# A change to a kernel

A Trainium2 kernel in Tile for eight cores. Each change is traced through the code before it is run; then its result is given, and at the end why.

## The inputs

From the reference program:

~~~python
kernel_name = 'mk_seq_preln_d1_jaxref_r8_db6601'
~~~

The reference program's inputs, by name, type and shape, before any split over the cores:

~~~text
L0_attn_resid: bfloat16 [4, 512, 512]
L0_attn_Wq: bfloat16 [512, 512]
L0_attn_Wk: bfloat16 [512, 128]
L0_attn_Wv: bfloat16 [512, 128]
L0_attn_Wo: bfloat16 [512, 512]
L0_ffn_W_gate: bfloat16 [1376, 512]
L0_ffn_W_up: bfloat16 [1376, 512]
L0_ffn_W_down: bfloat16 [512, 1376]
~~~

## The kernel

This version passes the check below.

~~~python
import math
import ml_dtypes
import numpy as np
import concourse.bass as bass
from concourse import mybir
ACT = mybir.ActivationFunctionType
ALU = mybir.AluOpType
AX = mybir.AxisListType
BF = mybir.dt.bfloat16
F32 = mybir.dt.float32
NEG = -1.0e30
GROUPS = [list(range(8))]
FT = [128] * 10 + [96]
T_COS, T_SIN, T_CQ, T_MN = 0, 256, 512, 768
T_W = 896
SAFE = 1.0e30
C_ID, C_S, C_RM, C_K1, C_COS, C_SIN = 0, 128, 640, 644, 645, 1157
C_A, C_W = 645, 1669
def input_shard_spec():
    every = ("core_a", "core_b", "hbm")
    return {
        "L0_attn_resid": (("core_a", "core_b"), None, None),
        "L0_ffn_W_gate": (every, None),
        "L0_ffn_W_up": (every, None),
        "L0_ffn_W_down": (every, None),
    }
def _rope_tables(pos):
    theta, factor, hi, lo, l0 = 500000.0, 32.0, 4.0, 1.0, 1024
    f32 = np.float32
    idx = np.arange(0, 16, 2, dtype=f32) / f32(16)
    freq = (f32(1.0 / (2.0 * math.pi)) * np.power(f32(theta), -idx)).astype(f32)
    scaled = np.where(freq < f32(lo / l0), freq / f32(factor), freq)
    smooth = np.clip((f32(l0) * freq - f32(lo)) / f32(hi - lo), 0.0, 1.0).astype(f32)
    fsm = (1.0 - smooth) * (freq / f32(factor)) + smooth * freq
    mid = (freq >= f32(lo / l0)) & (freq <= f32(hi / l0))
    freq = np.where(mid, fsm, scaled).astype(f32)
    phase = (f32(2.0 * math.pi) * pos.astype(f32)[:, None] * freq[None, :]).astype(f32)
    emb = np.concatenate([phase, phase], axis=-1)
    return np.cos(emb), np.sin(emb)
def _shift(pos):
    return np.where(pos == 0, 0.0, np.where(pos < 16, 15.0, np.where(pos < 64, 35.0, 50.0)))
def _tables():
    t = np.zeros((2, 128, T_W), np.float32)
    m = np.zeros((2, 128, 256), np.float32)
    for h in range(2):
        i = np.arange(256)
        pos = 128 * (i // 64) + 64 * h + i % 64
        cos, sin = _rope_tables(pos)
        t[h, :, T_COS : T_COS + 256] = np.tile(cos.T, (8, 1))
        t[h, :, T_SIN : T_SIN + 256] = np.tile(sin.T, (8, 1))
        t[h, 16::32, T_CQ : T_CQ + 256] = -4.0 * _shift(pos)
        p, q = np.arange(128)[:, None], np.arange(128)[None, :] % 64
        m[h] = np.where(np.arange(256)[None, :] <= pos[0:128, None], 0.0, NEG)
        t[h, :, T_MN : T_MN + 128] = np.where(p <= 64 * h + q, 3.0e38, 0.0)
    c = np.zeros((128, C_W), np.float32)
    c[:, C_ID : C_ID + 128] = np.eye(128)
    rot = np.zeros((128, 128), np.float32)
    for g in range(8):
        for d in range(8):
            rot[16 * g + d + 8, 16 * g + d] = -1.0
            rot[16 * g + d, 16 * g + d + 8] = 1.0
    for s in range(2):
        sel = np.zeros((128, 128), np.float32)
        for g in range(s, 8, 2):
            for d in range(16):
                sel[16 * g + d, 32 * (g // 2) + d] = 1.0
        c[:, C_S + 256 * s : C_S + 256 * s + 128] = sel
        c[:, C_S + 256 * s + 128 : C_S + 256 * s + 256] = rot @ sel
    for gi in range(4):
        c[32 * gi : 32 * gi + 32, C_RM + gi] = 1.0
    c[16::32, C_K1] = 1.0
    cos, sin = _rope_tables(np.arange(512))
    c[:, C_COS : C_COS + 512] = np.tile(cos.T, (8, 1))
    c[:, C_SIN : C_SIN + 512] = np.tile(sin.T, (8, 1))
    return tuple(a.astype(ml_dtypes.bfloat16) for a in (t, c, m))
def kernel(tc, ins, outs):
    nc = tc.nc
    x = ins["L0_attn_resid"]
    wq, wk, wv, wo = (ins["L0_attn_W" + n] for n in "qkvo")
    wg, wu, wd = (ins["L0_ffn_W_" + n] for n in ("gate", "up", "down"))
    out = outs[0]
    tab_np, con_np, msk_np = _tables()
    tab_d = nc.inline_tensor(tab_np, name="rope_and_masks")
    con_d = nc.inline_tensor(con_np, name="constants")
    msk_d = nc.inline_tensor(msk_np, name="causal_mask")
    with (
        tc.sbuf_pool(name="sb", bufs=1) as sb,
        tc.sbuf_pool(name="wk2", bufs=2) as w2,
        tc.sbuf_pool(name="wk4", bufs=4) as w4,
        tc.sbuf_pool(name="wp", bufs=6) as wp,
        tc.psum_pool(name="psc", bufs=1) as psc,
        tc.psum_pool(name="ps2", bufs=2) as ps2,
        tc.psum_pool(name="psm", bufs=3) as psm,
    ):
        xt = sb.tile([128, 4, 512], BF, name="xt")
        con = sb.tile([128, C_W], BF, name="con")
        wq_s = sb.tile([128, 4, 512], BF, name="wq_s")
        wk_s = sb.tile([128, 4, 128], BF, name="wk_s")
        wv_s = sb.tile([128, 4, 128], BF, name="wv_s")
        wo_s = sb.tile([128, 4, 512], BF, name="wo_s")
        wgn = sb.tile([128, 2, 2, 512], BF, name="wgn")
        wdn = sb.tile([64, 1376], BF, name="wdn")
        tab = sb.tile([128, T_W], BF, name="tab")
        xo = sb.tile([128, 2, 512], BF, name="xo")
        nhalf = sb.tile([128, 4], F32, name="nhalf")
        nc.gpsimd.memset(nhalf[:], -0.5)
        warm = sb.tile([128, 512], BF, name="warm")
        nc.vector.memset(warm[:], 0.0)
        nc.sync.dma_start(out=xt[:, 0, :], in_=x[0, 0:128, :])
        nc.scalar.dma_start(out=xt[:, 1, :], in_=x[0, 128:256, :])
        nc.sync.dma_start(out=wk_s[:], in_=wk.rearrange("(p k) n -> p k n", p=128))
        nc.sync.dma_start(out=con[:, 0:C_A], in_=con_d[:, 0:C_A])
        nc.scalar.dma_start(out=wq_s[:], in_=wq.rearrange("(p k) n -> p k n", p=128))
        nc.scalar.dma_start(out=con[:, C_A:], in_=con_d[:, C_A:])
        nc.sync.dma_start(out=xt[:, 2:4, :], in_=x[0, 256:512, :].rearrange("(j p) d -> p j d", p=128))
        nc.scalar.dma_start(out=wgn[:, 0, 0, :], in_=wg[0:128, :])
        nc.scalar.dma_start(out=wgn[0:44, 0, 1, :], in_=wg[128:172, :])
        h = nc.sync.snap(nc.sync.partition_id() % 2)
        nc.sync.dma_start(out=tab[:], in_=tab_d[bass.ds(h, 1)].rearrange("o p w -> (o p) w"))
        nc.sync.dma_start(out=wgn[:, 1, 0, :], in_=wu[0:128, :])
        nc.sync.dma_start(out=wgn[0:44, 1, 1, :], in_=wu[128:172, :])
        nc.sync.dma_start(out=wdn[:], in_=wd[:, :])
        nc.sync.dma_start(out=wv_s[:], in_=wv.rearrange("(p k) n -> p k n", p=128))
        for jj in range(2):
            nc.sync.dma_start(
                out=xo[64 * jj : 64 * jj + 64, :, :],
                in_=x.rearrange("o (t jj two p) d -> two jj p (o t) d", two=2, p=64, jj=2)[bass.ds(h, 1), jj].rearrange(
                    "o p t d -> (o p) t d"
                ),
            )
        nc.sync.dma_start(out=wo_s[:], in_=wo.rearrange("(k p) n -> p k n", p=128))
        msk = sb.tile([128, 256], BF, name="msk")
        nc.sync.dma_start(out=msk[:], in_=msk_d[bass.ds(h, 1)].rearrange("o p w -> (o p) w"))
        ident = con[:, C_ID : C_ID + 128]
        def warmup(n):
            pw = psc.tile([128, 512], F32, name="cx")
            for _ in range(n):
                nc.tensor.matmul(pw[:], lhsT=warm[:, 0:128], rhs=warm[:], start=True, stop=True)
        vaug = sb.tile([128, 4, 8, 17], BF, name="vaug")
        nc.gpsimd.memset(vaug[:], 1.0)
        mine = sb.tile([128, 2080], BF, name="mine")
        nc.gpsimd.memset(mine[96:128, 2016:2080], 0.0)
        wall = sb.tile([128, 8, 2080], BF, name="wall")
        left = sb.tile([128, 2, 4, 8, 44], BF, name="left")
        pd, pl = [], []
        for i in range(4):
            if i < 2:
                t_ = sb.tile([128, 2, 4, 128], BF, name=f"pl{i}")
                nc.vector.memset(t_[:, :, :, 0:64], 0.0)
                pl.append(t_)
            t_ = sb.tile([128, 4, 256], BF, name=f"pd{i}")
            nc.vector.memset(t_[:, :, 0:64], 0.0)
            pd.append(t_)
        rmask = sb.tile([128, 5], F32, name="rmask")
        class Norm:
            def __init__(self, srcs, dsts):
                self.srcs, self.dsts, self.n = srcs, dsts, len(srcs)
                self.st = w4.tile([128, 2, 6], F32, name="st")
                self.mv = w4.tile([128, 2, 2], F32, name="mv")
                self.rs = w4.tile([128, 2], F32, name="rs")
            def stats(self, i):
                nc.vector.bn_stats(out=self.st[:, i, :], in_=self.srcs[i])
                nc.vector.bn_aggr(out=self.mv[:, i, :], in_=self.st[:, i, :])
            def power(self):
                n = self.n
                nc.vector.tensor_scalar(
                    out=self.rs[:, 0:n], in0=self.mv[:, 0:n, 1], scalar1=1e-5, scalar2=None, op0=ALU.add
                )
                nc.gpsimd.tensor_tensor(out=self.rs[:, 0:n], in0=self.rs[:, 0:n], in1=nhalf[:, 0:n], op=ALU.pow)
            def apply(self, pool=0):
                for i in reversed(range(self.n)):
                    (nc.gpsimd if i < pool else nc.vector).tensor_scalar(
                        out=self.dsts[i],
                        in0=self.srcs[i],
                        scalar1=self.mv[:, i, 0:1],
                        scalar2=self.rs[:, i : i + 1],
                        op0=ALU.subtract,
                        op1=ALU.mult,
                    )
        xT = sb.tile([128, 4, 4, 128], BF, name="xT")
        qa = sb.tile([128, 2, 2, 4, 128], BF, name="qa")
        kz = sb.tile([128, 4, 2, 256], BF, name="kz")
        kps = [sb.tile([128, 2, 256], BF, name=f"kp{t}") for t in range(2)]
        wq_v = sb.tile([128, 4, 4, 128], BF, name="wq_v")
        class Half:
            def __init__(self, t):
                self.t = t
                self.xn = w2.tile([128, 2, 512], BF, name="xn")
                self.ln = Norm([xt[:, 2 * t, :], xt[:, 2 * t + 1, :]], [self.xn[:, 0, :], self.xn[:, 1, :]])
            def transpose(self, i, copy):
                pt = psm.tile([128, 4, 128], BF, name="mm")
                for k in range(4):
                    nc.tensor.transpose(pt[:, k, :], self.xn[:, i, :].rearrange("p (c k) -> p k c", k=4)[:, k], ident)
                copy(out=xT[:, :, 2 * self.t + i, :], in_=pt[:])
            def kproj(self):
                self.pk = psm.tile([128, 256], F32, name="mm")
                for k in range(4):
                    nc.tensor.matmul(
                        self.pk[:],
                        lhsT=wk_s[:, k, :],
                        rhs=xT[:, k, 2 * self.t : 2 * self.t + 2, :].rearrange("p j q -> p (j q)"),
                        start=k == 0,
                        stop=k == 3,
                    )
            def kab(self):
                self.ab = w2.tile([128, 2, 256], BF, name="abk")
                for r, o in ((0, C_COS + 256 * self.t), (1, C_SIN + 256 * self.t)):
                    nc.vector.tensor_tensor(out=self.ab[:, r], in0=self.pk[:], in1=con[:, o : o + 256], op=ALU.mult)
            def selk(self):
                pp = psm.tile([128, 2, 256], F32, name="mm")
                for s in range(2):
                    for r in range(2):
                        o = C_S + 256 * s + 128 * r
                        nc.tensor.matmul(
                            pp[:, s, :], lhsT=con[:, o : o + 128], rhs=self.ab[:, r], start=r == 0, stop=r == 1
                        )
                nc.scalar.activation(out=kps[self.t][:], in_=pp[:], func=ACT.Identity, bias=rmask[:, 4:5], scale=1.0)
            def kzs(self, gi, eng=nc.vector):
                eng.tensor_scalar(
                    out=kz[:, gi],
                    in0=kps[0][:],
                    scalar1=rmask[:, gi : gi + 1],
                    scalar2=None,
                    op0=ALU.mult,
                )
            def qproj(self):
                self.pq = psm.tile([128, 4, 128], F32, name="mm")
                for hh in range(4):
                    for k in range(4):
                        nc.tensor.matmul(
                            self.pq[:, hh, :],
                            lhsT=wq_v[:, k, hh],
                            rhs=xT[:, k, 2 * self.t : 2 * self.t + 2, bass.ds(hq, 64)],
                            start=k == 0,
                            stop=k == 3,
                        )
                self.qraw = w2.tile([128, 4, 128], BF, name="qraw")
                nc.scalar.copy(out=self.qraw[:], in_=self.pq[:])
            def qab_(self, eng=nc.vector):
                self.qab = w2.tile([128, 2, 4, 128], BF, name="abq")
                for r, o in ((0, T_COS + 128 * self.t), (1, T_SIN + 128 * self.t)):
                    eng.tensor_tensor(
                        out=self.qab[:, r],
                        in0=self.qraw[:],
                        in1=tab[:, o : o + 128].unsqueeze(1).broadcast_to([128, 4, 128]),
                        op=ALU.mult,
                    )
            def selq(self):
                self.ps = []
                for s in range(2):
                    ps = psm.tile([128, 4, 128], F32, name="mm")
                    for r in range(2):
                        o = C_S + 256 * s + 128 * r
                        nc.tensor.matmul(
                            ps.rearrange("p a q -> p (a q)"),
                            lhsT=con[:, o : o + 128],
                            rhs=self.qab[:, r].rearrange("p a q -> p (a q)"),
                            start=r == 0,
                            stop=r == 1,
                        )
                    self.ps.append(ps)
            def qas(self, s):
                o = T_CQ + 128 * self.t
                nc.vector.tensor_tensor(
                    out=qa[:, self.t, s],
                    in0=self.ps[s][:],
                    in1=tab[:, o : o + 128].unsqueeze(1).broadcast_to([128, 4, 128]),
                    op=ALU.add,
                )
            def vproj(self):
                t = self.t
                pv = psm.tile([128, 2, 128], F32, name="mm")
                for i in range(2):
                    for k in range(4):
                        nc.tensor.matmul(
                            pv[:, i, :], lhsT=xT[:, k, 2 * t + i, :], rhs=wv_s[:, k, :], start=k == 0, stop=k == 3
                        )
                return lambda: nc.scalar.copy(
                    out=vaug[:, 2 * t : 2 * t + 2].rearrange("p j g e -> p (j g) e")[:, :, 0:16],
                    in_=pv.rearrange("p j (g d) -> p (j g) d", g=8),
                )
        def weights_gu(i, copy):
            pa = ps2.tile([128, 4, 256], BF, name="sc")
            for k in range(4):
                nc.tensor.transpose(pa[:, k, 0:128], wgn[:, i, 0, 128 * k : 128 * k + 128], ident)
            for k in range(4):
                nc.tensor.transpose(pa[:, k, 128:172], wgn[0:44, i, 1, 128 * k : 128 * k + 128], ident[0:44, 0:44])
            return lambda: copy(
                out=mine[:, 688 * i : 688 * i + 688].rearrange("p (k f) -> p k f", k=4), in_=pa[:, :, 0:172]
            )
        dstd = mine[:, 1376:2080].rearrange("p (i d) -> p i d", i=11)
        wdv = wdn.rearrange("p (r f) -> p r f", r=8)
        stg = sb.tile([64, 352], BF, name="stg")
        def weights_dn():
            pa = psm.tile([128, 11, 64], BF, name="mm")
            for i in range(11):
                src = wdv[:, i, 0:128] if i < 8 else stg[:, 128 * (i - 8) : min(128 * (i - 7), 352)]
                nc.tensor.transpose(pa[0 : FT[i], i, :], src, ident[0:64, 0:64])
            def evac():
                nc.scalar.mul(out=dstd[:, 0:10, :], in_=pa[:, 0:10], mul=0.5)
                nc.scalar.mul(out=dstd[0:96, 10, :], in_=pa[0:96, 10], mul=0.5)
            return evac
        def gather():
            with tc.collective(replica_groups=GROUPS, shared_outs=[wall[:]], sems=1) as cc:
                inc = cc.remote_dma_broadcast_einops(wall[:], mine[:], remote_sem=cc.sems[0], repeat="R p f -> S p R f")
                yield
                cc.wait_inc(cc.sems[0], inc, acquire=[wall[:]])
            for w in range(2):
                nc.gpsimd.tensor_copy(
                    out=left[:, w],
                    in_=wall[:, :, 688 * w : 688 * w + 688].rearrange("p r (k f) -> p k r f", k=4)[:, :, :, 128:172],
                )
        ctxn = sb.tile([128, 2, 512], BF, name="ctxn")
        rng = sb.tile([128, 2, 4, 16], F32, name="rng")
        state = {"pd": 0}
        state.update(cx=None, raw=[], ready=[])
        def mask():
            work = state["raw"].pop(0)
            pt = work[-1]
            nc.vector.tensor_tensor(
                out=pt[:, :, 64:192],
                in0=pt[:, :, 64:192],
                in1=tab[:, T_MN : T_MN + 128].unsqueeze(1).broadcast_to([128, 4, 128]),
                op=ALU.min,
            )
            state["ready"].append(work)
        def context():
            t, s, gi, ptiles, pt = state["ready"].pop(0)
            g = 2 * gi + s
            if gi == 0:
                state["cx"] = psc.tile([128, 16, 17], F32, name="cx")
            cx = state["cx"]
            for hh in range(4):
                for kb, p in enumerate(ptiles):
                    nc.tensor.matmul(
                        cx[:, 4 * gi + hh, :],
                        lhsT=p[:, hh, :],
                        rhs=vaug[:, kb, g, :],
                        start=kb == 0,
                        stop=kb == len(ptiles) - 1,
                    )
            if gi < 3:
                return
            den, rc = rng[:, 0, 2 * t + s], rng[:, 1, 2 * t + s]
            nc.vector.tensor_scalar(out=den, in0=cx[:, :, 16], scalar1=1e-37, scalar2=None, op0=ALU.max)
            nc.vector.reciprocal(out=rc, in_=den)
            nc.vector.tensor_tensor(
                out=ctxn[:, t, :].rearrange("p (gi s e) -> p gi s e", gi=4, s=2)[:, :, s, :].rearrange(
                    "p gi (hh d) -> p gi hh d", hh=4
                ),
                in0=cx[:, :, 0:16].rearrange("p (gi hh) d -> p gi hh d", gi=4),
                in1=rc.rearrange("p (gi hh) -> p gi hh", gi=4).unsqueeze(3).broadcast_to([128, 4, 4, 16]),
                op=ALU.mult,
            )
        def flush(lag=0):
            while len(state["raw"]) > (lag > 0):
                mask()
            while len(state["raw"]) + len(state["ready"]) > lag:
                context()
        def step(s, gi):
            ptiles = []
            k0, k1 = kz[:, gi, s, 0:128], kz[:, gi, s, 128:256]
            sd = ps2.tile([128, 3, 256], F32, name="sc")
            for i, (kk, q0) in enumerate(((k1, 64), (k0, 0), (k0, 64))):
                nc.tensor.matmul(sd[:, i], lhsT=kk, rhs=qa[:, 0, s, :, q0 : q0 + 64], start=True, stop=True)
            pt = pd[state["pd"] % 4]
            state["pd"] += 1
            nc.scalar.activation(
                out=pt[:, :, 64:256].rearrange("p h (b q) -> p b h q", b=3),
                in_=sd.rearrange("p b (h q) -> p b h q", h=4),
                func=ACT.Exp,
                scale=0.25,
            )
            ptiles += [pt[:, :, 128:256], pt[:, :, 0:128]]
            state["raw"].append((0, s, gi, ptiles, pt))
            flush(2)
        def pair(s, gp):
            p = []
            for kb in range(4):
                q0 = 64 if kb == 3 else 0
                sc = ps2.tile([128, 2, 512], F32, name="sc")
                scv = sc[:, :, 0 : 4 * (128 - q0)]
                for j in range(2):
                    r = 32 * (2 * gp + j)
                    nc.tensor.matmul(
                        scv[:, j],
                        lhsT=kps[kb // 2][r : r + 32, s, 128 * (kb % 2) : 128 * (kb % 2) + 128],
                        rhs=qa[r : r + 32, 1, s, :, q0:128],
                        start=True,
                        stop=True,
                    )
                if kb == 3:
                    pt = pl[gp]
                else:
                    pt = wp.tile([128, 2, 4, 128], BF, name="p")
                nc.scalar.activation(
                    out=pt[:, :, :, q0:128],
                    in_=scv.rearrange("p j (h q) -> p j h q", h=4),
                    func=ACT.Exp,
                    scale=0.25,
                )
                p.append(pt)
                if kb >= 2:
                    v = pt[:, :, :, q0 : q0 + 64].rearrange("p j h q -> p (j h) q")
                    nc.vector.tensor_tensor(
                        out=v,
                        in0=v,
                        in1=tab[:, T_MN : T_MN + 64].unsqueeze(1).broadcast_to([128, 8, 64]),
                        op=ALU.min,
                    )
                if kb < 3:
                    yield
            for j in range(2):
                state["ready"].append((1, s, 2 * gp + j, [t_[:, j] for t_ in p], None))
            yield
        y = sb.tile([128, 2, 512], BF, name="y")
        recv = sb.tile([128, 2, 8, 512], BF, name="recv")
        def tail(t, again=False):
            ctxT = w2.tile([128, 4, 128], BF, name="ctxT")
            pt = psm.tile([128, 4, 128], BF, name="mm")
            for k in range(4):
                nc.tensor.transpose(pt[:, k, :], ctxn[:, t, 128 * k : 128 * k + 128], ident)
            nc.vector.tensor_copy(out=ctxT[:], in_=pt[:])
            yield
            po = psm.tile([128, 512], F32, name="mm")
            nc.tensor.matmul(po[:], lhsT=ident, rhs=xo[:, t, :], start=True, stop=False)
            for k in range(4):
                nc.tensor.matmul(po[:], lhsT=ctxT[:, k, :], rhs=wo_s[:, k, :], start=False, stop=k == 3)
            x1 = w2.tile([128, 512], F32, name="x1")
            x2 = w2.tile([128, 512], BF, name="x2")
            ln = Norm([po[:]], [x2[:]])
            ln.stats(0)
            ln.power()
            nc.scalar.copy(out=x1[:], in_=po[:])
            ln.apply()
            yield
            x2T = w2.tile([128, 4, 128], BF, name="x2T")
            pt = psm.tile([128, 4, 128], BF, name="mm")
            for k in range(4):
                nc.tensor.transpose(pt[:, k, :], x2[:, 128 * k : 128 * k + 128], ident)
            nc.vector.tensor_copy(out=x2T[:], in_=pt[:])
            yield
            hT = w2.tile([128, 11, 128], BF, name="hT")
            py = psm.tile([128, 512], F32, name="mm")
            def down(i0, i1):
                for i in range(i0, i1):
                    m = FT[i]
                    nc.tensor.matmul(
                        py[:],
                        lhsT=hT[0:m, i, :],
                        rhs=wall[0:m, :, 1376 + 64 * i : 1376 + 64 * i + 64],
                        start=i == 0,
                        stop=i == 10,
                    )
            groups = ((0, 2), (2, 4), (4, 6), (6, 8), (8, 10), (10, 11))
            for n_, (i0, i1) in enumerate(groups):
                m, n = FT[i0], i1 - i0
                if t or n_ >= 3:
                    pgu = ps2.tile([128, 2, 2, 128], F32, name="sc")
                else:
                    pgu = psm.tile([128, 2, 2, 128], F32, name="mm")
                th = w2.tile([128, 2, 128], BF, name="th")
                ga = w2.tile([128, 2, 128], BF, name="ga")
                for w in range(2):
                    for i in range(i0, i1):
                        for k in range(4):
                            if i < 8:
                                lt = wall[:, i, 688 * w + 172 * k : 688 * w + 172 * k + 128]
                            else:
                                lt = left[:, w, k].rearrange("p r f -> p (r f)")[:, 128 * (i - 8) : 128 * (i - 8) + FT[i]]
                            nc.tensor.matmul(
                                pgu[0:m, w, i - i0, :], lhsT=lt, rhs=x2T[:, k, :], start=k == 0, stop=k == 3
                            )
                    if w == 0:
                        nc.scalar.activation(out=th[0:m, 0:n], in_=pgu[0:m, 0, 0:n], func=ACT.Tanh, scale=0.5)
                        nc.vector.scalar_tensor_tensor(
                            out=ga[0:m, 0:n],
                            in0=th[0:m, 0:n],
                            scalar=1.0,
                            in1=pgu[0:m, 0, 0:n],
                            op0=ALU.add,
                            op1=ALU.mult,
                        )
                    else:
                        nc.vector.tensor_tensor(
                            out=hT[0:m, i0:i1, :], in0=ga[0:m, 0:n], in1=pgu[0:m, 1, 0:n], op=ALU.mult
                        )
                    yield
                if n_:
                    down(*groups[n_ - 1])
                    yield
            down(*groups[-1])
            yield
            nc.vector.tensor_tensor(out=y[:, t, :], in0=py[:], in1=x1[:], op=ALU.add)
            with tc.collective(replica_groups=GROUPS, shared_outs=[recv[:, t]], sems=1) as cc:
                inc = cc.remote_dma_broadcast_einops(
                    recv[:, t], y[:, t, :], remote_sem=cc.sems[0], repeat="R p f -> S p R f"
                )
                cc.wait_inc(cc.sems[0], inc, acquire=[recv[:, t]])
            ov = out.rearrange("b (t jj h p) d -> t jj h p b d", t=2, jj=2, h=2)
            for jj in range(2):
                for hh in range(2):
                    (nc.gpsimd if again else nc.sync).dma_start(
                        out=ov[t, jj, hh],
                        in_=recv[64 * jj : 64 * jj + 64, t].rearrange("p (b h) d -> h p b d", h=2)[hh],
                    )
        def drive(gen, n):
            for _ in range(n):
                next(gen, None)
        t0, t1 = tail(0), tail(1)
        E = mybir.EngineType
        pcopy = nc.gpsimd.tensor_copy
        h0, h1 = Half(0), Half(1)
        with tc.manual_schedule(engines={E.PE, E.DVE, E.Activation, E.Pool}):
            hq = nc.tensor.snap(64 * (nc.tensor.partition_id() % 2))
            warmup(11)
            h0.ln.stats(0)
            h0.ln.stats(1)
            h0.ln.power()
            h0.ln.apply()
            nc.vector.tensor_copy(out=rmask[:], in_=con[:, C_RM : C_RM + 5])
            for k in range(4):
                (pcopy if k % 2 else nc.scalar.copy)(
                    out=wq_v[:, k].rearrange("p hh (g e) -> p hh g e", g=8),
                    in_=wq_s[:, k, :].rearrange("p (g hh e) -> p hh g e", g=8, hh=4),
                )
            h0.transpose(0, nc.scalar.copy)
            h0.transpose(1, nc.vector.tensor_copy)
            warmup(1)
            h0.kproj()
            h0.qproj()
            h0.kab()
            pcopy(out=stg.rearrange("p (r f) -> p r f", r=8), in_=wdv[:, :, 128:172])
            h1.ln.stats(0)
            e0 = weights_gu(0, nc.scalar.copy)
            h0.selk()
            h0.qab_()
            e0()
            h1.ln.stats(1)
            h1.ln.power()
            e1 = weights_gu(1, nc.scalar.copy)
            h0.selq()
            h0.kzs(0)
            e1()
            h0.qas(0)
            dn = weights_dn()
            dn()
            step(0, 0)
            ga = gather()
            next(ga)
            h0.kzs(1)
            v0 = h0.vproj()
            v0()
            h0.kzs(2)
            h1.ln.apply(1)
            step(0, 1)
            h1.transpose(1, nc.scalar.copy)
            h0.kzs(3)
            step(0, 2)
            h0.qas(1)
            step(0, 3)
            h1.transpose(0, nc.vector.tensor_copy)
            step(1, 0)
            h1.kproj()
            step(1, 1)
            h1.kab()
            h1.qproj()
            step(1, 2)
            h1.selk()
            step(1, 3)
            h1.qab_()
            v1 = h1.vproj()
            flush()
            v1()
            h1.selq()
            h1.qas(0)
            drive(t0, 1)
            p0, p1, p2, p3 = pair(0, 0), pair(0, 1), pair(1, 0), pair(1, 1)
            drive(p0, 2)
            drive(t0, 1)
            h1.qas(1)
            drive(p0, 1)
            next(ga, None)
            drive(p0, 1)
            drive(t0, 1)
            drive(p1, 1)
            flush()
            for p_, f in ((p1, 1), (p1, 1), (p1, 1), (p2, 2), (p2, 1), (p2, 1), (p2, 1), (p3, 1), (p3, 0), (p3, 0), (p3, 0)):
                drive(t0, f)
                drive(p_, 1)
                if p_ is not p1:
                    flush()
            drive(t0, 1)
            flush()
            drive(t0, 2)
            drive(t1, 1)
            drive(t0, 1)
            drive(t1, 1)
            drive(t0, 6)
            drive(t1, 1)
        drive(t0, 99)
        okp = sb.tile([128, 129], F32, name="okp")
        ok = sb.tile([128, 16], BF, name="ok")
        oks = sb.tile([128, 8, 16], BF, name="oks")
        nc.gpsimd.memset(ok[:], 1.0)
        nc.vector.tensor_scalar(
            out=okp[:, 0:128], in0=rng.rearrange("p c a b -> p (c a b)"), scalar1=SAFE, scalar2=None, op0=ALU.is_le
        )
        nc.vector.tensor_reduce(out=ok[:, 0:1], in_=okp[:, 0:128], axis=AX.X, op=ALU.min)
        with tc.collective(replica_groups=GROUPS, shared_outs=[oks[:]], sems=1) as cc:
            inc = cc.remote_dma_broadcast_einops(oks[:], ok[:], remote_sem=cc.sems[0], repeat="R p f -> S p R f")
            cc.wait_inc(cc.sems[0], inc, acquire=[oks[:]])
        drive(t1, 4)
        nc.vector.tensor_reduce(out=okp[:, 128:129], in_=oks.rearrange("p r f -> p (r f)"), axis=AX.X, op=ALU.min)
        one = sb.tile([128, 1], F32, name="one")
        nc.vector.memset(one[:], 1.0)
        pc = psc.tile([128, 16, 17], F32, name="cx")
        nc.tensor.matmul(pc[0:1, 0, 0:1], lhsT=okp[:, 128:129], rhs=one[:], start=True, stop=True)
        flag = sb.tile([1, 1], mybir.dt.int32, name="flag")
        nc.vector.tensor_scalar(out=flag[:], in0=pc[0:1, 0, 0:1], scalar1=127.5, scalar2=None, op0=ALU.is_lt)
        drive(t1, 99)
        def true_max():
            ident32 = sb.tile([128, 128], F32, name="ident32")
            nc.vector.tensor_copy(out=ident32[:], in_=ident)
            dm = sb.tile([128, 4, 32], F32, name="dm")
            nc.vector.memset(dm[:], 0.0)
            for t in range(2):
                n = 256 * (t + 1)
                for s in range(2):
                    for hh in range(4):
                        for gi in range(4):
                            ps = psm.tile([128, 512], F32, name="mm")
                            r = slice(32 * gi, 32 * gi + 32)
                            for i in range(t + 1):
                                nc.tensor.matmul(
                                    ps[:, 256 * i : 256 * i + 256],
                                    lhsT=qa[r, t, s, hh, :],
                                    rhs=kps[i][r, s, :],
                                    start=True,
                                    stop=i < t,
                                )
                            nc.tensor.matmul(ps[:, n - 256 : n], lhsT=ident, rhs=msk[:], start=False, stop=True)
                            nc.vector.tensor_reduce(
                                out=dm[:, gi, 16:17], in_=ps[:, 0:n], axis=AX.X, op=ALU.max, negate=True
                            )
                        pt = psm.tile([128, 128], F32, name="mm")
                        nc.tensor.transpose(pt[:], dm.rearrange("p g e -> p (g e)"), ident32[:])
                        nc.vector.tensor_tensor(
                            out=qa[:, t, s, hh, :], in0=qa[:, t, s, hh, :], in1=pt[:], op=ALU.add
                        )
        bad = nc.values_load(flag[:], engines=(E.PE, E.DVE, E.Activation, E.Pool))
        with tc.If(bad != 0):
            true_max()
            for t in range(2):
                for i in range(8):
                    if t == 0:
                        step(i // 4, i % 4)
                    elif i % 2 == 0:
                        drive(pair(i // 4, i % 4 // 2), 9)
                        flush()
                flush()
                drive(tail(t, True), 99)
~~~

## The check

Each version is built for the chip and then run in the instruction-level simulator with its race detector on. The run must end, and the outputs must be finite and agree with the reference within bounds. A version can fail by a data race, a semaphore race, a deadlock, NaN or inf, wrong values, a read of memory that it has not written, or a refusal by the build. The simulator fills memory that was never written with NaN and refuses most reads of bytes that still belong to an earlier tile. Tile gives a tile its slot at its first write; tiles of one tag take their slots in the order in which the code first writes them, while other ready work may be reordered; a deadlock over slots is found when the kernel is built.

## Change 1, to the kernel above

~~~diff
--- before.py
+++ after.py
@@ -455,7 +455,7 @@
             groups = ((0, 2), (2, 4), (4, 6), (6, 8), (8, 10), (10, 11))
             for n_, (i0, i1) in enumerate(groups):
                 m, n = FT[i0], i1 - i0
-                if t or n_ >= 3:
+                if t or n_ >= 4:
                     pgu = ps2.tile([128, 2, 2, 128], F32, name="sc")
                 else:
                     pgu = psm.tile([128, 2, 2, 128], F32, name="mm")
@@ -585,19 +585,21 @@
             drive(t0, 1)
             drive(p1, 1)
             flush()
-            for p_, f in ((p1, 1), (p1, 1), (p1, 1), (p2, 2), (p2, 1), (p2, 1), (p2, 1), (p3, 1), (p3, 0), (p3, 0), (p3, 0)):
-                drive(t0, f)
-                drive(p_, 1)
-                if p_ is not p1:
+            order = "a1a1a1a2Fa1a2a2a3Fa3aaa3aaFaab"
+            for c in order:
+                if c == "a":
+                    drive(t0, 1)
+                elif c == "F":
                     flush()
-            drive(t0, 1)
-            flush()
-            drive(t0, 2)
-            drive(t1, 1)
+                elif c == "b":
+                    drive(t1, 1)
+                else:
+                    drive((p0, p1, p2, p3)[int(c)], 1)
             drive(t0, 1)
             drive(t1, 1)
-            drive(t0, 6)
+            drive(t0, 4)
             drive(t1, 1)
+        drive(t0, 99)
         drive(t0, 99)
         okp = sb.tile([128, 129], F32, name="okp")
         ok = sb.tile([128, 16], BF, name="ok")
~~~

### Trace

1. The diff, in its order.
 - Hunk 1: in `tail`, `if t or n_ >= 4` replaces `n_ >= 3`. For `t == 0`, group 3 takes its `pgu` from `psm` (tag `mm`, 3 banks) and no longer from `ps2` (tag `sc`, 2 slots of 2 banks).
 - Hunk 2a: the loop over `(p_, f)` becomes a walk over `order = "a1a1a1a2Fa1a2a2a3Fa3aaa3aaFaab"`. It touches the generators `t0`, `t1`, `p0`..`p3`, the lists in `state`, and tags `p`, `sc`, `mm`, `cx`.
 - Hunk 2b: after the loop come t0 1, t1 1, t0 4, t1 1.
 - Hunk 2c: a second `drive(t0, 99)`.

2. Hunk 1, the shape. `pgu` is `[128, 2, 2, 128]` F32, so 512 × 4 = 2048 bytes per partition, exactly one bank. That fits an `mm` slot. The pools total 1 + 2·2 + 3 = 8 banks, as before. The operands stay TensorE writes with ScalarE and VectorE reads, which PSUM permits.

3. Hunk 1, slots. Can group 3 in `mm` starve? `py` gets its slot at its first write, `down(0, 2)`, and keeps it until `y` is formed. Two `mm` slots are left.
 - Group 2's `pgu` is read by the `th`, `ga` and `hT` instructions, all issued before group 3's first matmul, so group 3 finds a slot whose readers are already queued ahead of it.
 - Groups 4 and 5 use `sc`, whose earlier users are `sc` tiles read by `Exp` directly after their matmuls.
 - `t1`'s `pt` and `po` then share the two slots: `pt` is freed by the `ctxT` copy, and `po` by the `x1` copy and `ln.apply`. None of these waits on a later instruction.
 No cycle appears here.

4. Hunk 2a, trips of `t0`. The yields in `tail` number 3 up to `x2T`, then 2 for group 0, 3 each for groups 1 to 5 (15), and 1 after the last `down`: 21. The 22nd `next` forms `y` and sends. Before the loop `t0` has 3 drives. The letters `a` in `order` are 4 before the first F, 4 more before the second, 4 up to the last `3`, 2 before the third F and 2 after: 16. So 19 at the end of the loop, then 1 and 4 give 24, and the surplus is absorbed by `next(gen, None)`. The new `drive(t0, 99)` does nothing. The tail of half 0 is complete.

5. Does `t0` read `wall` too early? Its first read is in the 4th `next`, at the first `a`. `next(ga, None)` stands before the loop and carries `cc.wait_inc(..., acquire=[wall[:]])` and the copies into `left`. The order is kept.

6. Hunk 2a, trips of the pairs. `pair` has `if kb < 3: yield` and, after the loop and after `state["ready"].append(...)`, one more `yield`. So four `next` calls are needed before the contexts are queued: kb 0, kb 1, kb 2, then kb 3 with the append.
 - `p0`: 2 + 1 + 1 = 4 before the loop. Complete.
 - `p1`: 1 before the loop, and four `1` characters (`a1a1a1`, then `a1` after the first F). Total 5; the third of them already does kb 3 and the append, and the last only ends the generator.
 - `p2`: characters `2` are one before the first F and two in `a2a2`. Total 3.
 - `p3`: characters `3` are one before the second F, one in `a3`, one after `aaa`. Total 3.
 The old list gave `p2` four entries and `p3` four entries.

7. Is a fourth drive of `p2` or `p3` given elsewhere? After the loop only `t0` and `t1` are driven. The calls in the final `tc.If` create fresh generators with `pair(i // 4, i % 4 // 2)` and run only if `bad != 0`. So on the main path kb 3 never runs for s = 1, and neither `append` for gi 0..3 with t = 1, s = 1 takes place.

8. What do the flushes do, then? The first F handles `p1`'s gi 2 and 3, which are ready since its fourth `next`; at gi 3 `context` writes `ctxn[:, 1]` for s = 0, and `rng[:, :, 2]`. The second F and the third F find `ready` empty. `context` for (1, 1, gi) is never called.

9. Who writes the missing bytes? The only writer of `ctxn` is the `tensor_tensor` in `context`, with `[:, :, s, :]`. For t = 1 the s = 1 blocks are four groups of 64 of the 512 columns: 64..127, 192..255, 320..383, 448..511. No memset of `ctxn` exists. The same holds for `rng[:, 0, 3]` and `rng[:, 1, 3]`, index 2·1 + 1 = 3.

10. Who reads them? `b` in `order` is the first `next` of `t1`: `nc.tensor.transpose(pt[:, k, :], ctxn[:, t, 128 * k : 128 * k + 128], ident)` with t = 1. Each k covers 64 written and 64 unwritten columns. The unwritten SBUF holds the simulator's NaN. `ctxn` is one tile in a `bufs=1` pool with its own name, so the bytes belong to no earlier tile and the refusal for stale tiles does not apply; the rest of the tile was written, so it has a slot.

11. Where does the NaN go? Unless a read of it is refused on the way, `ctxT` carries it, then the matmul with `wo_s` sums over those channels, so every element of `po` is NaN, then `x1`, `x2`, `py`, `y[:, 1]`, `recv[:, 1]` and the output rows of half 1. Independently, `okp` compares all of `rng`, NaN included. Even if a false comparison made `bad` nonzero and the repair path rewrote the half, the NaN would already have travelled through the main tail.

12. Remaining places, briefly. Tag `p` has 6 slots: `p0` 3 and `p1` 3; `p2`'s three reuse `p0`'s after the flush before the loop, and `p3`'s three reuse `p1`'s after the first F. `p3` starts after that F, so no slot cycle. Each set of contexts in `cx` is read out at gi 3 before the next `cx` tile is written.

13. Weighing. The group 3 move closes on its 2048-byte bank and the two free `mm` slots. The missing fourth drives of `p2` and `p3` are certain on every schedule: half of `ctxn[:, 1]` and two slices of `rng` are read unwritten. Since such memory is filled with NaN, the expected first sign is NaN on the way to the output; a direct report of an unwritten read is the near alternative.

Verdict before the run: it produces NaN or inf (chance of passing: 3 in 100).

### Result

The version read memory that it had not written, or went out of bounds.

~~~text
concourse.bass_interp.WorkerFailure: Worker process crashed during simulation: 1 (exit code 1), 2 (exit code 1), 3 (exit code 1), 4 (exit code 1), 5 (exit code 1), 6 (exit code 1), 7 (exit code 1), 8 (exit code 1)
Worker 1 raised RuntimeError: Attempt to read data for sbuf tensor rng_177 (id: 38) accessed memory that's partially uninitialized
(The other workers' errors are in this exception's `raised`, and on stderr.)
~~~

## Trying a fix

Steps 6 and 9 found this: `rng_177` is `rng`, read whole by the `okp` comparison, with `rng[:, 0, 3]` and `rng[:, 1, 3]` never written. In `order`, the fourth `1` must become a `2`, and `p3` needs one more `3` before the last `F`.

~~~diff
--- before.py
+++ after.py
@@ -586,5 +586,5 @@
             drive(p1, 1)
             flush()
-            order = "a1a1a1a2Fa1a2a2a3Fa3aaa3aaFaab"
+            order = "a1a1a1a2Fa2a2a2a3Fa3a3aa3aaFaab"
             for c in order:
                 if c == "a":
~~~

Each of `p1`, `p2` and `p3` now gets four drives. The second `F` handles `p2`'s groups 0 and 1, the third `p3`'s 2 and 3, which writes the missing parts of `rng` and `ctxn` before `b`. The count of `a` stays 16. The last `3` falls while group 4 of `t0` holds one `sc` slot, and the other serves the pair. Tag `p` needs at most six slots. A hidden race or slot fault remains a small risk. Chance of passing: 88 in 100.

The patched version passed the check.

The run confirms that the patch cures the fault in the simulator; the patched version was not run on a chip. It adds no wait and keeps the group 3 move and the string-driven order, though neither was tested alone. "must become a `2`" is too strong: adding a `2` before the second `F` and keeping the fourth `1` would serve, since that surplus drive of `p1` only ends the generator.

## Why change 1 failed

The rule that decides it comes from the code and the check: a generator's effect exists only once the `next` that reaches it is given, and the simulator refuses most reads of bytes that no instruction wrote, the `okp` comparison's among them. `pair` queues its contexts in its fourth `next`. Before the change the list of `(p_, f)` entries, with the drive of `p1` before the loop, gave `p1`, `p2` and `p3` four drives each. The string of change 1 gave `p2` and `p3` only three, so the contexts that write `rng[:, 0, 3]` and `rng[:, 1, 3]` never ran, and the `okp` comparison read those bytes.

On a chip the output would be at risk too: the main path never computes attention for s = 1 of half 1, so leftover SBUF bytes enter that half's output unless the leftovers happen to trip the `SAFE` test and its recomputation. Not run.

The trace in hindsight. The verdict named the wrong kind of failure, though the cause was reached: steps 6 to 8 decide it, and their counts hold.

Step 13 is false in "the expected first sign is NaN on the way to the output": the first sign was the refused read of `rng`, the "near alternative" it named. Step 11's "NaN included" is false likewise: `okp` does take in all of `rng`, but that read was refused. Step 11's other path, NaN through `po` to the output, is not shown by the result. Its dismissal of the repair path does not hold either: the arm under `tc.If(bad != 0)` ends in `tail(t, True)`, which writes `out` again for both halves, so NaN in the main tail would not by itself leave NaN in the output.

The patched version keeps the group 3 move to `psm`, so its pass in the simulator supports the conclusions of steps 2 and 3. One detail of step 3 is inexact: the earlier `sc` users are not all read by `Exp`, since group 4's `pgu`, an `sc` tile before group 5's, is read by the `th`, `ga` and `hT` instructions.

To carry over. When an interleaving of generators is rewritten as a string, count the drives of each generator against the `next` that does its last effect, and find which bytes stay unwritten and which reads meet them. Where the checker refuses unwritten reads, expect that report before any NaN in the output.
